# A change to a kernel

A Trainium2 kernel in raw Bass. Each change is traced through the code before it is run; then its result is given, and at the end why.

## The kernel

This version passes the check below. Parts that the changes do not touch are left out, as marked.

~~~python
from contextlib import ExitStack
import concourse.bass as bass
from concourse import mybir
F32 = mybir.dt.float32
F32R = mybir.dt.float32r
BF16 = mybir.dt.bfloat16
I32 = mybir.dt.int32
U32 = mybir.dt.uint32
ALU = mybir.AluOpType
ACT = mybir.ActivationFunctionType
AX = mybir.AxisListType
P = 128
LN_EXP = "natural_log_exp_and_others"
def build(nc, x, Wq, Wk, Wkg1, Wkg2, bkg2, Wv, Wg, bg, Wo, ln1_w, ln2_w, W1, W3, W2,
          gate_w, gate_b, fc1_w, fc1_b, fc2_w, fc2_b, alpha, out):
    B, L, D = x.shape
    HK = Wq.shape[1]
    H = 16
    KD = HK // H
    HD = D // H
    MLP = W1.shape[1]
    E, _, F = fc1_w.shape
    T = B * L
    TT = L // P
    KB = D // P
    MB = -(-MLP // P)
    MLAST = MLP - (MB - 1) * P
    FB = F // P
    DB = P // H
# ... lines 30 to 34 left out
    PAIR = 2
    TILE = PAIR * P
    NV = E * FB + 2 * KB + 1
    COLS = T // P + 4 * PAIR
# ... lines 39 to 47 left out
    with ExitStack() as ctx:
# ... lines 49 to 53 left out
        def sem(name):
            return ctx.enter_context(nc.semaphore(name))
        ring = [psum("ring0", [P, L]), psum("ring1", [P, L])]
        mix_ps = psum("mix_ps", [P, TT, D])
        up_ps = [psum("up0_ps", [P, L]), psum("up1_ps", [P, L])]
# ... lines 59 to 71 left out
        def s1(name, shape, dt=F32):
            return sb(name, shape, dt, one)
        xin = s1("xin", [P, TT, D])
# ... lines 75 to 104 left out
        y_keep = s1("y_keep", [P, TT, D])
        x_keep = s1("x_keep", [P, TT, D])
        x1x = s1("x1x", [P, TT, D])
        gate_sb = s1("gate_sb", [P, KB, E])
        gb_bc = s1("gb_bc", [P, E])
        al_bc = s1("al_bc", [P, E])
        earlier = s1("earlier", [P, P], BF16)
        ones_bf = s1("ones_bf", [P, P], BF16)
# ... lines 113 to 122 stand in the diff
        logit = s1("logit", [P, TT, E])
        top = s1("top", [P, TT, 8])
        topi = s1("topi", [P, TT, 8], U32)
        topf = s1("topf", [P, TT, 2])
        chosen = s1("chosen", [P, 2, TT, E])
        picked = s1("picked", [P, 2, TT, E])
        mask = s1("mask", [P, TT, E], BF16)
# ... lines 130 to 139 stand in the diff
        over = s1("over", [P, E, T // TILE])
# ... lines 141 to 153 left out
        o_sb = s1("o_sb", [P, TT, H, HD])
        o_sq = s1("o_sq", [P, TT, H, HD])
        ogT = [s1(f"ogT{i}", [P, KB, L], F32R) for i in range(2)]
        x1 = s1("x1", [P, TT, D])
# ... lines 158 to 200 left out
        w_mlp = sem("w_mlp")
# ... lines 202 to 207 left out
        y_ready = sem("y_ready")
# ... lines 209 to 227 left out
        v_lo = sem("v_lo")
# ... lines 229 to 235 stand in the diff
        qs_ready = sem("qs_ready")
        qs_used = sem("qs_used")
        o_copied = sem("o_copied")
# ... lines 239 to 247 left out
        x1_ready = sem("x1_ready")
        x1x_ready = sem("x1x_ready")
        x1_squares = sem("x1_squares")
# ... lines 251 to 265 left out
        ln2_stat = sem("ln2_stat")
# ... lines 267 to 271 left out
        x3T_ps = sem("x3T_ps")
# ... lines 273 to 278 stand in the diff
        slot_ps = sem("slot_ps")
        record_ready = sem("record_ready")
# ... lines 281 to 318 left out
        def late(eng, s, v):
            if not (isinstance(v, int) and v <= 0):
                settled(eng, s, v)
        def settled(eng, s, v):
            eng.wait_ge(s, v)
            if not isinstance(v, int):
                eng.sem_inc(passed[eng.engine], 1)
# ... lines 326 to 332 left out
        def _(sp):
# ... lines 334 to 354 left out
            sp.dma_start(raw_2[0:MLAST, MB - 1, :], W2[(MB - 1) * P:MLP, :]).then_inc(ld_w2, 16)
            sp.dma_start(b2_bc[:], fc2_b.partition_broadcast(P)).then_inc(ld_small, 16)
            sp.wait_ge(pads_set, 4)
            sp.dma_start(table_view, fill[:]).then_inc(filled, 16)
            def store(b):
                settled(sp, x2_ready, 2 * (b + 1))
# ... lines 361 to 374 stand in the diff
                if e == 0:
                    sp.wait_ge(qs_used, HD * B)
                else:
                    sp.wait_ge(ew1_split, e)
                sp.dma_start(raw_e1[:], fc1_w[e].rearrange("(k p) n -> p k n", p=P)).then_inc(ld_e1, 16)
# ... lines 380 to 386 left out
        def _(pool):
# ... lines 388 to 395 left out
            nc.gpsimd.affine_select(out=ident[:], in_=ident[:], compare_op=ALU.not_equal, fill=1.0, base=0,
                                    pattern=[[-1, P]], channel_multiplier=1).then_inc(const_ready, 1)
            nc.gpsimd.affine_select(out=spread_f[:].rearrange("p j (h k) -> p j h k", k=KD),
                                    in_=spread_f[:].rearrange("p j (h k) -> p j h k", k=KD),
                                    compare_op=ALU.is_equal, fill=0.0, base=0,
                                    pattern=[[-H, DB], [-1, H], [0, KD]], channel_multiplier=1).then_inc(const_ready, 1)
            nc.gpsimd.affine_select(out=gather_k[:], in_=gather_k[:], compare_op=ALU.is_ge, fill=0.0, base=0,
                                    pattern=[[-KD, H]], channel_multiplier=1).then_inc(const_ready, 1)
            pool.wait_ge(const_ready, 3)
            nc.gpsimd.affine_select(out=gather_k[:], in_=gather_k[:], compare_op=ALU.is_ge, fill=0.0, base=KD - 1,
                                    pattern=[[KD, H]], channel_multiplier=-1).then_inc(const_ready, 1)
            nc.gpsimd.affine_select(out=earlier[:], in_=earlier[:], compare_op=ALU.is_gt, fill=0.0, base=0,
                                    pattern=[[1, P]], channel_multiplier=-1).then_inc(const_ready, 1)
            nc.gpsimd.iota(eight[:], pattern=[[1, E]], base=0, channel_multiplier=0,
# ... lines 410 to 428 stand in the diff
                    settled(pool, q_ready, b + 1)
                late(pool, qs_used, HD * b + d - 1)
                nc.gpsimd.tensor_tensor(qs[d % 2][:], state[d % 2][:], q_sb[:], ALU.mult).then_inc(qs_ready, 1)
            def write_records(b):
                settled(pool, record_ready, b + 1)
                pool.wait_ge(filled, 16)
                for k in range(2):
                    for t in range(TT):
                        nc.gpsimd.indirect_dma_start(
                            out=table_dram, out_offset=bass.IndirectOffsetOnAxis(ap=where[:, k, t:t + 1], axis=0),
# ... lines 439 to 457 stand in the diff
                    settled(pool, xt_ready, i)
                nc.gpsimd.tensor_copy(row_in[:], table[:, bass.ds(PAIR * i, PAIR), 0]).then_inc(row_in_ready, 1)
                settled(pool, row_in_ready, i + 1)
# ... lines 461 to 497 left out
            settled(pool, gathered, 16 * PAIR * (last + 4))
            settled(pool, added, 16 * PAIR * (last + 1))
        @block.tensor
        def _(pe):
# ... lines 502 to 514 stand in the diff
                for kb in range(KB):
# ... lines 516 to 526 left out
                for kb in range(KB):
# ... lines 528 to 533 stand in the diff
                        if isinstance(b, int) and b == 0:
# ... lines 535 to 552 left out
            def spread_v(b, d):
                if d < 2:
                    pe.wait_ge(g_ready, 2 * b + d + 1)
                else:
                    pe.wait_ge(kv_ready, HD * b + d - 1)
                if d == 0 and isinstance(b, int) and b == 0:
                    pe.wait_ge(spread_ready, 1)
                m, j = divmod(d, DB)
                nc.tensor.matmul(ring[d % 2][:], spread[:, j, :], vT[0][:, m, :], start=True, stop=False)
                nc.tensor.matmul(ring[d % 2][:], spread[:, j, :], vT[1][:, m, :],
                                 start=False, stop=True).then_inc(vrep_ps, 1)
            def sum_keys(b, d):
# ... lines 565 to 584 stand in the diff
                    for kb in range(KB):
                        last = product(res_ps[:, t, :], [z[:, kb, t * P:(t + 1) * P] for z in ogT],
                                       [w[:, kb, :] for w in wo], kb == 0, kb == KB - 1)
                    last.then_inc(wo_ps, 1)
            def mlp_in(b):
                pe.wait_ge(zn2_ready, TT * (b + 1))
                for kb in range(KB):
                    for t in range(TT):
                        last = nc.tensor.transpose(up_ps[kb][:, t * P:(t + 1) * P], zn2[:, t, kb * P:(kb + 1) * P], ident[:])
                    last.then_inc(zn2T_ps, 1)
                pe.wait_ge(zn2T_lo, KB * (b + 1))
# ... lines 596 to 609 left out
            def mlp_down(b, f):
                pe.wait_ge(hT_lo, MB * b + f + 1)
                if f == 0:
                    pe.wait_ge(x1_ready, 2 * (b + 1))
                K = P if f < MB - 1 else MLAST
                for t in range(TT):
                    last = product(res_ps[:, t, :], [z[0:K, t * P:(t + 1) * P] for z in hT[f % 2]],
# ... lines 617 to 649 stand in the diff
                    if d % 2 == 0:
                        mlp_up(b, f)
                    else:
                        mlp_gate(b, f)
                        if f >= 1:
# ... lines 655 to 677 stand in the diff
            def turn(i, first=False):
# ... lines 679 to 721 left out
        def _(act):
# ... lines 723 to 725 left out
            def attn_norm(b):
                act.wait_ge(ln_var, TT * (b + 1))
                nc.scalar.activation(small[:, 0, :], mv[:, :, 1], ACT.Ln, bias=eps[:, 0:1]).then_inc(ln_rstd, 1)
                act.wait_ge(ln_rstd, 3 * b + 1)
                nc.scalar.activation(small[:, 1, :], small[:, 0, :], ACT.Exp, scale=-1.0).then_inc(ln_rstd, 1)
                nc.scalar.activation(small[:, 2, :], small[:, 0, :], ACT.Exp, scale=-0.5).then_inc(ln_rstd, 1)
                act.wait_ge(ln_ms, b + 1)
# ... lines 733 to 743 stand in the diff
                late(act, qs_ready, HD * b)
                nc.scalar.copy(q_sb[:], ring[1][:]).then_inc(q_ready, 1)
                act.wait_ge(z_ps, b + 1)
                late(act, lsig_ready, b)
                nc.scalar.activation(soft[:], ring[0][:], ACT.Abs, bias=cols[:, BK_C:BK_C + 1]).then_inc(z_abs, 1)
                act.wait_ge(z_abs, b + 1)
                nc.scalar.activation(soft[:], soft[:], ACT.Exp, scale=-1.0).then_inc(z_exp, 1)
# ... lines 751 to 753 left out
                late(act, kv_ready, HD * b)
                nc.scalar.mul(k_sb[:], ring[1][:], SCALE).then_inc(k_ready, 1)
# ... lines 756 to 761 stand in the diff
            def head_norm(b):
                act.wait_ge(gn_var, b + 1)
                nc.scalar.activation(o_sum[:, 2], o_sum[:, 1], ACT.Ln, scale=1.0 / HD, bias=eps[:, 0:1]).then_inc(gn_ln, 1)
                act.wait_ge(gn_ln, b + 1)
                nc.scalar.activation(o_sum[:, 3], o_sum[:, 2], ACT.Exp, scale=-0.5).then_inc(gn_rstd, 1)
            def out_proj(b):
                for kb in range(KB):
                    act.wait_ge(ogT_ps, KB * b + kb + 1)
# ... lines 770 to 778 stand in the diff
                for kb in range(KB):
                    act.wait_ge(zn2T_ps, KB * b + kb + 1)
                    nc.scalar.activation(ogT[0][:, kb, :], up_ps[kb][:], ACT.Copy,
                                         scale=cols[:, LN2_C + kb:LN2_C + kb + 1]).then_inc(zn2T_hi, 1)
            def silu_gate(b):
                act.wait_ge(g_ready, 2 * (b + 1))
                late(act, og_ready, b)
                nc.scalar.activation(silu_g[:], g_sb[:], ACT.Silu).then_inc(silu_ready, 1)
            def mlp(b, f):
                act.wait_ge(h1_ps, MB * b + f + 1)
                if f > 0:
                    act.wait_ge(prod_ready, MB * b + f)
                nc.scalar.activation(act1[:], up_ps[0][:], ACT.Silu).then_inc(act1_ready, 1)
                act.wait_ge(prod_ready, MB * b + f + 1)
# ... lines 793 to 811 stand in the diff
                if i == 1:
                    act.wait_ge(pads_set, 2)
                nc.scalar.copy(w[0][:], raw[:]).then_inc(w_mlp_hi, 1)
# ... lines 815 to 837 stand in the diff
            def gelu(i, e, first=False):
# ... lines 839 to 865 left out
        def _(dve):
# ... lines 867 to 872 left out
            def attn_norm(b):
                dve.wait_ge(ld_x, 16 * (b + 1))
                for t in range(TT):
                    V.bn_stats(stats[:, t, :], xin[:, t, :]).then_inc(ln_stat, 1)
                for t in range(TT):
                    settled(dve, ln_stat, TT * b + t + 1)
                    V.bn_aggr(mv[:, t, :], stats[:, t, :]).then_inc(ln_var, 1)
# ... lines 880 to 886 stand in the diff
                dve.wait_ge(ln_rms, 2 * b + 2)
                late(dve, znT_ps, KB * b)
                for t in range(TT):
                    dve.wait_ge(y_ready, TT * b + t + 1)
                    V.tensor_scalar(zn[:, t, :], y[:, t, :], small[:, 5, t:t + 1], None, ALU.mult).then_inc(zn_ready, 1)
            def attn_split(b):
                for kb in range(KB):
# ... lines 894 to 906 stand in the diff
            def attn_gate(b):
                late(dve, silu_ready, b)
                for m in range(2):
                    dve.wait_ge(g_ps, 2 * b + m + 1)
                    V.tensor_tensor(g_sb[:, 2 * m:2 * m + 2, :], ring[m][:].rearrange("p (t d) -> p t d", d=D),
                                    bg_bc[:].unsqueeze(1).broadcast_to([P, 2, D]), ALU.add).then_inc(g_ready, 1)
            def scan(b, d):
                n = HD * b + d
                dve.wait_ge(vrep_ps, n + 1)
                if d == 0:
                    dve.wait_ge(k_ready, b + 1)
                    dve.wait_ge(decay_ready, b + 1)
                late(dve, state_ready, n - 1)
                V.tensor_tensor(kv[d % 2][:], ring[d % 2][:], k_sb[:], ALU.mult).then_inc(kv_ready, 1)
# ... lines 921 to 945 stand in the diff
                dve.wait_ge(gn_chain, 4 * b + 4)
                V.tensor_tensor(o3, o3, over_d(sm[:, 3]), ALU.mult).then_inc(og_ready, 1)
            def out_proj(b):
                for kb in range(KB):
# ... lines 950 to 960 stand in the diff
                dve.wait_ge(x1_ready, 2 * (b + 1))
                for t in range(TT):
                    V.tensor_scalar(zn2[:, t, :], x1[:, t, :], rms[:, 1, t:t + 1], None, ALU.mult).then_inc(zn2_ready, 1)
                for kb in range(KB):
                    dve.wait_ge(zn2T_hi, KB * b + kb + 1)
                    V.scalar_tensor_tensor(ogT[1][:, kb, :], up_ps[kb][:], cols[:, LN2_C + kb:LN2_C + kb + 1],
                                           ogT[0][:, kb, :].bitcast(F32), ALU.mult, ALU.subtract).then_inc(zn2T_lo, 1)
            def mlp(b, f):
                dve.wait_ge(act1_ready, MB * b + f + 1)
                dve.wait_ge(h3_ps, MB * b + f + 1)
                late(dve, hT_lo, MB * b + f)
                V.tensor_tensor(prod[:], up_ps[1][:], act1[:], ALU.mult).then_inc(prod_ready, 1)
                dve.wait_ge(hT_hi, MB * b + f + 1)
                V.tensor_tensor(hT[f % 2][1][:], prod[:], hT[f % 2][0][:].bitcast(F32), ALU.subtract).then_inc(hT_lo, 1)
            def residual(b):
                dve.wait_ge(hT_used, MB * (b + 1))
                dve.wait_ge(x1x_ready, b + 1)
                late(dve, x2_stored, 16 * b)
# ... lines 979 to 1047 stand in the diff
            dve.wait_ge(ld_qk, 48)
            V.tensor_copy(wqk[0][:], raw_qk[:]).then_inc(split_raw, 1)
            kg1_in = raw_kg1[:].unsqueeze(2).broadcast_to([P, KB, P // LOWRANK, LOWRANK])
# ... lines 1051 to 1062 left out
            V.tensor_copy(wg[0][:], raw_g[:]).then_inc(split_raw, 1)
            dve.wait_ge(split_raw, 4)
# ... lines 1065 to 1071 stand in the diff
                scan(0, d)
                if d in (3, 6, 9):
# ... lines 1074 to 1103 stand in the diff
            V.tensor_tensor(over[:], up_ps[1][:, 0:E].unsqueeze(2).broadcast_to([P, E, T // TILE]),
                            tile_steps[:].unsqueeze(1).broadcast_to([P, E, T // TILE]), ALU.is_gt).then_inc(bounds_chain, 1)
            dve.wait_ge(bounds_chain, 2)
            V.tensor_reduce(tiles_f[:], over[:], AX.X, ALU.add).then_inc(bounds_chain, 1)
            dve.wait_ge(bounds_chain, 3)
            V.tensor_scalar(tiles_f[:], tiles_f[:], float(MIN_TILES), None, ALU.max).then_inc(bounds_chain, 1)
# ... lines 1110 to 1198 left out
~~~

## The check

Each version is built for the chip and then run in the instruction-level simulator with its race detector on. The run must end, and the outputs must be finite and agree with the reference within bounds. A version can fail by a data race, a semaphore race, a deadlock, NaN or inf, wrong values, a read of memory that it has not written, or a refusal by the build. The simulator fills memory that was never written with NaN and refuses most reads of bytes that still belong to an earlier tile. The race detector takes semaphore waits and drains, with what follows from them, as order. Queue order serves between TensorE's matmuls and transposes, except in the row-tile case below; on another engine it does not order a compute instruction's write after an earlier compute instruction's read, whatever the distance. It also counts as data races, when nothing orders them, two engines on one PSUM bank and 32-partition quadrant, reads included; two matmuls from different row tiles of one tiling mode into one bank and quadrant; and two Pool instructions in which different Q7 cores both read or both write the same 16 partitions, the cores being counted from each operand's start partition. A wait on an engine's compute instruction covers its earlier compute instructions. Most reads of SBUF or PSUM bytes last written under another tensor's name are refused, padding included.

## Change 1, to the kernel above

~~~diff
--- before.py
+++ after.py
@@ -113,10 +113,9 @@
         eight = s1("eight", [P, E])
         token_id = s1("token_id", [P, T // P], I32)
         tile_steps = s1("tile_steps", [P, T // TILE])
-        first_slot = s1("first_slot", [P, E])
+        first_number = s1("first_number", [P, E])
         o_sum = s1("o_sum", [P, 4, TT, H])
         rms = s1("rms", [P, 2, TT])
-        x1_sq = s1("x1_sq", [P, D])
         stats2 = s1("stats2", [P, TT, 6])
         mv2 = s1("mv2", [P, TT, 2])
         small2 = s1("small2", [P, 2, TT])
@@ -130,10 +129,11 @@
         taken = s1("taken", [P, E])
         taken_t = s1("taken_t", [P, E])
         taken_bf = s1("taken_bf", [P, E], BF16)
-        score = s1("score", [P, 6, TT])
-        pos = s1("pos", [P, 3, 2, TT])
+        scores = s1("scores", [P, 6, TT])
+        number = s1("number", [P, TT, E])
+        numbered = s1("numbered", [P, 2, TT, E])
+        pos = s1("pos", [P, 2, TT])
         pos_i = s1("pos_i", [P, 3, 2, TT], I32)
-        pos_f = s1("pos_f", [P, 2, 2, TT])
         where = s1("where", [P, 2, TT], I32)
         record = s1("record", [P, 2, TT, 4], I32)
         fill = s1("fill", [P, E * COLS, 4], I32)
@@ -229,7 +229,8 @@
         g_ps = sem("g_ps")
         g_ready = sem("g_ready")
         silu_ready = sem("silu_ready")
-        kept = sem("kept")
+        kept_y = sem("kept_y")
+        kept_x = sem("kept_x")
         vrep_ps = sem("vrep_ps")
         kv_ready = sem("kv_ready")
         state_ready = sem("state_ready")
@@ -273,6 +274,8 @@
         x3T_ready = sem("x3T_ready")
         gate_ps = sem("gate_ps")
         route_chain = sem("route_chain")
+        logits_read = sem("logits_read")
+        number_read = sem("number_read")
         score_diff = sem("score_diff")
         score_exp = sem("score_exp")
         mask_ready = sem("mask_ready")
@@ -361,14 +364,26 @@
                 sp.dma_start(out_tiles[:, bass.ds(TT * b, TT), :], x2[:]).then_inc(x2_stored, 16)
                 settled(sp, x3_ready, TT * (b + 1))
                 sp.dma_start(normed_tiles[:, bass.ds(TT * b, TT), :], x3[:]).then_inc(x3_stored, 16)
+            def keep(b):
+                settled(sp, y_ready, TT * (b + 1))
+                late(sp, x1_ready, 2 * b)
+                sp.dma_start(y_keep[:], y[:]).then_inc(kept_y, 16)
+                late(sp, x1x_ready, b)
+                sp.dma_start(x_keep[:], xin[:]).then_inc(kept_x, 16)
             def load(b):
-                settled(sp, kept, 2 * b)
+                settled(sp, kept_x, 16 * b)
                 settled(sp, zn_ready, TT * b)
                 sp.dma_start(xin[:], x_tiles[:, bass.ds(TT * b, TT), :]).then_inc(ld_x, 16)
+            keep(0)
             load(1)
-            with sp.Fori(0, B - 2) as b:
+            keep(1)
+            load(2)
+            with sp.Fori(0, B - 3) as b:
                 store(b)
-                load(b + 2)
+                keep(b + 2)
+                load(b + 3)
+            store(B - 3)
+            keep(B - 1)
             store(B - 2)
             store(B - 1)
             for e in range(E):
@@ -410,19 +425,13 @@
                            allow_small_or_imprecise_dtypes=True).then_inc(const_ready, 1)
             nc.gpsimd.iota(tile_steps[:], pattern=[[TILE, T // TILE]], base=0, channel_multiplier=0,
                            allow_small_or_imprecise_dtypes=True).then_inc(const_ready, 1)
-            nc.gpsimd.iota(first_slot[:], pattern=[[COLS, E]], base=0, channel_multiplier=0,
+            nc.gpsimd.iota(first_number[:], pattern=[[COLS * P, E]], base=0, channel_multiplier=0,
                            allow_small_or_imprecise_dtypes=True).then_inc(const_ready, 1)
             nc.gpsimd.iota(token_id[:], pattern=[[P, T // P]], base=0, channel_multiplier=1).then_inc(const_ready, 1)
             nc.gpsimd.memset(record[:], 0).then_inc(const_ready, 1)
             nc.gpsimd.memset(fill[:], 0).then_inc(pads_set, 1)
             pool.wait_ge(pads_set, 3)
             nc.gpsimd.memset(fill[:, :, 1:2], NOWHERE).then_inc(pads_set, 1)
-            def keep(b):
-                settled(pool, y_ready, TT * (b + 1))
-                late(pool, x1_ready, 2 * b)
-                nc.gpsimd.tensor_copy(y_keep[:], y[:]).then_inc(kept, 1)
-                late(pool, x1x_ready, b)
-                nc.gpsimd.tensor_copy(x_keep[:], xin[:]).then_inc(kept, 1)
             def query(b, d):
                 settled(pool, state_ready, HD * b + d + 1)
                 if d == 0:
@@ -439,19 +448,17 @@
                             in_=record[:, k, t, :], in_offset=None).then_inc(recorded, 16)
             def residual(b):
                 settled(pool, x1_ready, 2 * (b + 1))
-                settled(pool, kept, 2 * (b + 1))
+                settled(pool, kept_x, 16 * (b + 1))
                 late(pool, x2_ready, 2 * b)
                 nc.gpsimd.tensor_tensor(x1x[:], x1[:], x_keep[:], ALU.add).then_inc(x1x_ready, 1)
-            keep(0)
             for d in range(HD):
                 query(0, d)
+            residual(0)
             with pool.Fori(0, B - 1) as b:
-                residual(b)
-                keep(b + 1)
                 for d in range(HD):
                     query(b + 1, d)
                 write_records(b)
-            residual(B - 1)
+                residual(b + 1)
             write_records(B - 1)
             def fetch(i, first=False):
                 if not first:
@@ -502,13 +509,14 @@
             pe.wait_ge(ld_vec, 64)
             pe.wait_ge(const_ready, 9)
             nc.tensor.transpose(up_ps[0][:, 0:NV], vec_rows[:], ident[0:NV, 0:NV]).then_inc(vecT_ps, 1)
-            def attn_in(b):
+            def zn_turn(b):
                 pe.wait_ge(zn_ready, TT * (b + 1))
                 for kb in range(KB):
                     late(pe, kv_ready, HD * b)
                     for t in range(TT):
                         last = nc.tensor.transpose(ring[kb][:, t * P:(t + 1) * P], zn[:, t, kb * P:(kb + 1) * P], ident[:])
                     last.then_inc(znT_ps, 1)
+            def attn_in(b):
                 pe.wait_ge(znT_lo, KB * (b + 1))
                 if isinstance(b, int) and b == 0:
                     pe.wait_ge(w_attn, 2)
@@ -528,6 +536,7 @@
                     last = product(ring[1][:], [w[:, 1, kb, :] for w in wqk], [z[:, kb, :] for z in znT],
                                    kb == 0, kb == KB - 1)
                 last.then_inc(k_ps, 1)
+            def values(b):
                 for m in range(2):
                     if m == 0:
                         pe.wait_ge(z_min, b + 1)
@@ -565,20 +574,22 @@
                 pe.wait_ge(qs_ready, HD * b + d + 1)
                 if d == 0:
                     late(pe, o_copied, 2 * b)
+                    late(pe, number_read, b - 1)
                 for t in range(TT):
                     last = nc.tensor.matmul(mix_ps[:, t, d * H:(d + 1) * H], qs[d % 2][:, t * P:(t + 1) * P],
                                             gather_k[:], start=True, stop=True)
                 last.then_inc(qs_used, 1)
-            def out_proj(b):
+            def out_turn(b):
                 pe.wait_ge(og_ready, b + 1)
                 for kb in range(KB):
                     if kb == 0:
-                        late(pe, record_ready, b)
+                        late(pe, logits_read, b)
                     for t in range(TT):
                         last = nc.tensor.transpose(
                             up_ps[kb][:, t * P:(t + 1) * P],
                             o_sb[:, t].rearrange("p h d -> p (h d)")[:, kb * P:(kb + 1) * P], ident[:])
                     last.then_inc(ogT_ps, 1)
+            def out_proj(b):
                 pe.wait_ge(ogT_lo, KB * (b + 1))
                 late(pe, x2_ready, 2 * b)
                 for t in range(TT):
@@ -617,33 +628,30 @@
                                    [w[0:K, f, :] for w in w2], f == 0 and t % 2 == 0, f == MB - 1,
                                    skip_group_check=True)
                 last.then_inc(hT_used, 1)
-            def route(b):
+            def x3_turn(b):
                 pe.wait_ge(x3_ready, TT * (b + 1))
                 pe.wait_ge(prod_ready, MB * (b + 1))
                 for kb in range(KB):
                     for t in range(TT):
                         last = nc.tensor.transpose(up_ps[kb][:, t * P:(t + 1) * P], x3[:, t, kb * P:(kb + 1) * P], ident[:])
                     last.then_inc(x3T_ps, 1)
+            def gate(b):
                 pe.wait_ge(x3T_ready, KB * (b + 1))
                 for t in range(TT):
                     for kb in range(KB):
                         last = nc.tensor.matmul(up_ps[0][:, t * E:(t + 1) * E], x3T[:, kb, t * P:(t + 1) * P],
                                                 gate_sb[:, kb, :], start=kb == 0, stop=kb == KB - 1)
                 last.then_inc(gate_ps, 1)
+            def slots(b):
                 pe.wait_ge(mask_ready, 2 * b + 1)
-                for t in range(TT):
-                    dst = up_ps[1][:, t * E:(t + 1) * E]
+                pe.wait_ge(o_copied, 2 * min(b + 2, B) if isinstance(b, int) else 2 * (b + 2))
+                for t in range(TT):
+                    dst = mix_ps[:, 0, t * E:(t + 1) * E]
                     nc.tensor.matmul(dst, earlier[:], mask[:, t, :], start=True, stop=False)
                     for t2 in range(t):
                         nc.tensor.matmul(dst, ones_bf[:], mask[:, t2, :], start=False, stop=False)
                     last = nc.tensor.matmul(dst, ones_bf[:], taken_bf[:], start=False, stop=True)
                 last.then_inc(slot_ps, 1)
-            attn_in(0)
-            for d in range(HD):
-                spread_v(0, d)
-                if d >= 1:
-                    sum_keys(0, d - 1)
-            sum_keys(0, HD - 1)
             def ffn_step(b, d):
                 f = d // 2
                 if f < MB:
@@ -655,23 +663,53 @@
                             mlp_down(b, f - 1)
                 elif d == 2 * MB:
                     mlp_down(b, MB - 1)
-            pe.wait_ge(w_mlp, 4)
-            with pe.Fori(0, B - 1) as b:
-                attn_in(b + 1)
-                out_proj(b)
-                mlp_in(b)
+            def scan_and_mlp(b):
                 for d in range(HD):
                     spread_v(b + 1, d)
                     if d >= 1:
                         sum_keys(b + 1, d - 1)
                     ffn_step(b, d)
+            zn_turn(0)
+            attn_in(0)
+            values(0)
+            for d in range(HD):
+                spread_v(0, d)
+                if d >= 1:
+                    sum_keys(0, d - 1)
+            zn_turn(1)
+            sum_keys(0, HD - 1)
+            attn_in(1)
+            values(1)
+            pe.wait_ge(w_mlp, 4)
+            out_turn(0)
+            out_proj(0)
+            mlp_in(0)
+            with pe.Fori(0, B - 2) as b:
+                scan_and_mlp(b)
+                zn_turn(b + 2)
                 sum_keys(b + 1, HD - 1)
-                route(b)
+                x3_turn(b)
+                attn_in(b + 2)
+                gate(b)
+                values(b + 2)
+                out_turn(b + 1)
+                slots(b)
+                out_proj(b + 1)
+                mlp_in(b + 1)
+            scan_and_mlp(B - 2)
+            sum_keys(B - 1, HD - 1)
+            x3_turn(B - 2)
+            gate(B - 2)
+            out_turn(B - 1)
+            slots(B - 2)
             out_proj(B - 1)
             mlp_in(B - 1)
             for d in range(HD):
                 ffn_step(B - 1, d)
-            route(B - 1)
+            x3_turn(B - 1)
+            gate(B - 1)
+            pe.wait_ge(number_read, B - 1)
+            slots(B - 1)
             pe.wait_ge(mask_ready, 2 * B)
             pe.wait_ge(record_ready, B)
             nc.tensor.matmul(up_ps[1][:, 0:E], ones_bf[:], taken_bf[:], start=True, stop=True).then_inc(count_ps, 1)
@@ -733,11 +771,12 @@
                 nc.scalar.activation(small[:, 4, :], small[:, 3, :], ACT.Ln, bias=eps[:, 0:1]).then_inc(ln_rms, 1)
                 act.wait_ge(ln_rms, 2 * b + 1)
                 nc.scalar.activation(small[:, 5, :], small[:, 4, :], ACT.Exp, scale=-0.5).then_inc(ln_rms, 1)
-            def attn_in(b):
+            def zn_high(b):
                 for kb in range(KB):
                     act.wait_ge(znT_ps, KB * b + kb + 1)
                     nc.scalar.activation(znT[0][:, kb, :], ring[kb][:], ACT.Copy,
                                          scale=cols[:, LN1_C + kb:LN1_C + kb + 1]).then_inc(znT_hi, 1)
+            def attn_in(b):
                 act.wait_ge(kg1_ps, b + 1)
                 nc.scalar.copy(kg1_sb[:], ring[0][0:LOWRANK, :]).then_inc(kg1_ready, 1)
                 act.wait_ge(q_ps, b + 1)
@@ -756,6 +795,7 @@
                 act.wait_ge(lsig_ready, b + 1)
                 late(act, state_ready, HD * b)
                 nc.scalar.activation(decay[:], lsig[:], ACT.Exp, scale=1.0 / NORMALIZER).then_inc(decay_ready, 1)
+            def values(b):
                 for m in range(2):
                     act.wait_ge(v_ps, 2 * b + m + 1)
                     nc.scalar.copy(vT[0][:, m, :], ring[m][:]).then_inc(v_hi, 1)
@@ -770,9 +810,9 @@
                     nc.scalar.copy(ogT[0][:, kb, :], up_ps[kb][:]).then_inc(ogT_hi, 1)
                 act.wait_ge(x1_ready, 2 * (b + 1))
                 for t in range(TT):
-                    nc.scalar.activation(x1_sq[:], x1[:, t, :], ACT.Square,
+                    nc.scalar.activation(o_sq[:, t].rearrange("p h d -> p (h d)"), x1[:, t, :], ACT.Square,
                                          accum_out=rms[:, 0, t:t + 1]).then_inc(x1_squares, 1)
-                    act.wait_ge(x1_squares, TT * b + t + 1)
+                act.wait_ge(x1_squares, TT * (b + 1))
                 nc.scalar.activation(rms[:, 1, :], rms[:, 0, :], ACT.Ln, scale=1.0 / D, bias=eps[:, 0:1]).then_inc(rms_ln, 1)
                 act.wait_ge(rms_ln, b + 1)
                 nc.scalar.activation(rms[:, 1, :], rms[:, 1, :], ACT.Exp, scale=-0.5).then_inc(rms_ready, 1)
@@ -793,19 +833,23 @@
                 if f >= 2:
                     act.wait_ge(hT_used, MB * b + f - 1)
                 nc.scalar.copy(hT[f % 2][0][:], prod[:]).then_inc(hT_hi, 1)
-            def route(b):
+            def route_norm(b):
                 act.wait_ge(ln2_var, TT * (b + 1))
                 nc.scalar.activation(small2[:, 0, :], mv2[:, :, 1], ACT.Ln, bias=eps[:, 0:1]).then_inc(ln2_ln, 1)
                 act.wait_ge(ln2_ln, b + 1)
                 nc.scalar.activation(small2[:, 1, :], small2[:, 0, :], ACT.Exp, scale=-0.5).then_inc(ln2_rstd, 1)
+            def x3_copy(b):
                 for kb in range(KB):
                     act.wait_ge(x3T_ps, KB * b + kb + 1)
                     nc.scalar.copy(x3T[:, kb, :], up_ps[kb][:]).then_inc(x3T_ready, 1)
+            def score(b):
                 act.wait_ge(score_diff, b + 1)
-                nc.scalar.activation(score[:, 1, :], score[:, 0, :], ACT.Exp).then_inc(score_exp, 1)
+                nc.scalar.activation(scores[:, 1, :], scores[:, 0, :], ACT.Exp).then_inc(score_exp, 1)
             nc.scalar.preload_act_table_set(LN_EXP)
             attn_norm(0)
+            zn_high(0)
             attn_in(0)
+            values(0)
             silu_gate(0)
             for i, (raw, w, ld, n) in enumerate([(raw_o, wo, ld_o, 16), (raw_1, w1, ld_w1, 16), (raw_3, w3, ld_w3, 16)]):
                 act.wait_ge(ld, n)
@@ -815,23 +859,42 @@
             act.wait_ge(ld_w2, 32)
             nc.scalar.copy(w2[0][:, 0:MB - 1, :], raw_2[:, 0:MB - 1, :])
             nc.scalar.copy(w2[0][0:MLAST, MB - 1, :], raw_2[0:MLAST, MB - 1, :]).then_inc(w_mlp_hi, 1)
-            with act.Fori(0, B - 1) as b:
-                nc.scalar.preload_act_table_set(LN_EXP)
-                attn_norm(b + 1)
-                head_norm(b)
-                attn_in(b + 1)
-                out_proj(b)
+            nc.scalar.preload_act_table_set(LN_EXP)
+            attn_norm(1)
+            zn_high(1)
+            attn_in(1)
+            head_norm(0)
+            values(1)
+            out_proj(0)
+            with act.Fori(0, B - 2) as b:
                 silu_gate(b + 1)
                 for f in range(MB):
                     mlp(b, f)
                 nc.scalar.preload_act_table_set(LN_EXP)
-                route(b)
+                attn_norm(b + 2)
+                route_norm(b)
+                zn_high(b + 2)
+                x3_copy(b)
+                attn_in(b + 2)
+                head_norm(b + 1)
+                values(b + 2)
+                score(b)
+                out_proj(b + 1)
+            silu_gate(B - 1)
+            for f in range(MB):
+                mlp(B - 2, f)
+            nc.scalar.preload_act_table_set(LN_EXP)
+            route_norm(B - 2)
+            x3_copy(B - 2)
             head_norm(B - 1)
+            score(B - 2)
             out_proj(B - 1)
             for f in range(MB):
                 mlp(B - 1, f)
             nc.scalar.preload_act_table_set(LN_EXP)
-            route(B - 1)
+            route_norm(B - 1)
+            x3_copy(B - 1)
+            score(B - 1)
             def x_high(i):
                 act.wait_ge(xT_ps, i + 1)
                 nc.scalar.copy(xT[0][:], ring[0][:].rearrange("p (k t) -> p k t", k=KB)).then_inc(xT_hi, 1)
@@ -880,7 +943,7 @@
                 dve.wait_ge(ln_rstd, 3 * b + 2)
                 V.tensor_tensor(small[:, 3, :], mv[:, :, 1], small[:, 1, :], ALU.mult).then_inc(ln_ms, 1)
                 dve.wait_ge(ln_rstd, 3 * b + 3)
-                late(dve, kept, 2 * b)
+                late(dve, kept_y, 16 * b)
                 for t in range(TT):
                     V.tensor_scalar(y[:, t, :], xin[:, t, :], mv[:, t, 0:1], small[:, 2, t:t + 1],
                                     ALU.subtract, ALU.mult).then_inc(y_ready, 1)
@@ -894,13 +957,15 @@
                     dve.wait_ge(znT_hi, KB * b + kb + 1)
                     V.scalar_tensor_tensor(znT[1][:, kb, :], ring[kb][:], cols[:, LN1_C + kb:LN1_C + kb + 1],
                                            znT[0][:, kb, :].bitcast(F32), ALU.mult, ALU.subtract).then_inc(znT_lo, 1)
-            def attn_decay(b):
+            def decay_min(b):
                 dve.wait_ge(z_abs, b + 1)
                 late(dve, decay_ready, b)
                 V.tensor_scalar(lsig[:], ring[0][:], cols[:, BK_C:BK_C + 1], 0.0, ALU.add, ALU.min).then_inc(z_min, 1)
+            def decay_log(b):
                 dve.wait_ge(z_ln, b + 1)
                 dve.wait_ge(z_min, b + 1)
                 V.tensor_tensor(lsig[:], lsig[:], soft[:], ALU.subtract).then_inc(lsig_ready, 1)
+            def v_low(b):
                 for m in range(2):
                     dve.wait_ge(v_hi, 2 * b + m + 1)
                     V.tensor_tensor(vT[1][:, m, :], ring[m][:], vT[0][:, m, :].bitcast(F32), ALU.subtract).then_inc(v_lo, 1)
@@ -921,25 +986,28 @@
                 dve.wait_ge(kv_ready, n + 1)
                 late(dve, qs_ready, n - 1)
                 V.tensor_tensor_scan(state[d % 2][:], decay[:], kv[d % 2][:], 0.0, ALU.mult, ALU.add).then_inc(state_ready, 1)
-            def head_norm(b):
+            o3 = o_sb[:].rearrange("p t h d -> p (t h) d")
+            sq3 = o_sq[:].rearrange("p t h d -> p (t h) d")
+            sm = o_sum[:].rearrange("p c t h -> p c (t h)")
+            def over_d(v):
+                return v.unsqueeze(2).broadcast_to([P, TT * H, HD])
+            def take_heads(b):
                 dve.wait_ge(qs_used, HD * (b + 1))
                 late(dve, ogT_ps, KB * b)
                 for m in range(2):
                     V.tensor_copy(o_sb[:, 2 * m:2 * m + 2].rearrange("p t h d -> p t d h"),
                                   mix_ps[:, 2 * m:2 * m + 2, :].rearrange("p t (d h) -> p t d h", h=H)).then_inc(o_copied, 1)
                 dve.wait_ge(o_copied, 2 * (b + 1))
-                o3 = o_sb[:].rearrange("p t h d -> p (t h) d")
-                sq3 = o_sq[:].rearrange("p t h d -> p (t h) d")
-                sm = o_sum[:].rearrange("p c t h -> p c (t h)")
-                def over_d(v):
-                    return v.unsqueeze(2).broadcast_to([P, TT * H, HD])
                 V.tensor_reduce(sm[:, 0], o3, AX.X, ALU.add).then_inc(gn_chain, 1)
                 dve.wait_ge(gn_chain, 4 * b + 1)
                 V.scalar_tensor_tensor(o3, over_d(sm[:, 0]), -1.0 / HD, o3, ALU.mult, ALU.add).then_inc(gn_chain, 1)
+            def head_var(b):
                 dve.wait_ge(gn_chain, 4 * b + 2)
+                late(dve, x1_squares, TT * b)
                 V.tensor_tensor(sq3, o3, o3, ALU.mult).then_inc(gn_chain, 1)
                 dve.wait_ge(gn_chain, 4 * b + 3)
                 V.tensor_reduce(sm[:, 1], sq3, AX.X, ALU.add).then_inc(gn_var, 1)
+            def head_scale(b):
                 dve.wait_ge(silu_ready, b + 1)
                 V.tensor_tensor(o3, o3, silu_g[:].rearrange("p t (h d) -> p (t h) d", d=HD), ALU.mult).then_inc(gn_chain, 1)
                 dve.wait_ge(gn_rstd, b + 1)
@@ -950,11 +1018,12 @@
                     dve.wait_ge(ogT_hi, KB * b + kb + 1)
                     V.tensor_tensor(ogT[1][:, kb, :], up_ps[kb][:], ogT[0][:, kb, :].bitcast(F32),
                                     ALU.subtract).then_inc(ogT_lo, 1)
+            def residual_1(b):
                 late(dve, x1x_ready, b)
                 for m in range(2):
                     dve.wait_ge(wo_ps, TT * b + 2 * m + 2)
                     if m == 0:
-                        dve.wait_ge(kept, 2 * b + 1)
+                        dve.wait_ge(kept_y, 16 * (b + 1))
                     V.tensor_tensor(x1[:, 2 * m:2 * m + 2, :], res_ps[:, 2 * m:2 * m + 2, :],
                                     y_keep[:, 2 * m:2 * m + 2, :], ALU.add).then_inc(x1_ready, 1)
                 dve.wait_ge(rms_ready, b + 1)
@@ -979,69 +1048,78 @@
                 for m in range(2):
                     V.tensor_tensor(x2[:, 2 * m:2 * m + 2, :], res_ps[:, 2 * m:2 * m + 2, :],
                                     x1x[:, 2 * m:2 * m + 2, :], ALU.add).then_inc(x2_ready, 1)
-            RC = 34
-            def route(b):
-                c = [0]
-                def link(ins):
-                    c[0] += 1
-                    ins.then_inc(route_chain, 1)
-                    settled(dve, route_chain, RC * b + c[0])
+            RC = 28
+            def need(b, n):
+                settled(dve, route_chain, RC * b + n)
+            def route_norm(b):
                 dve.wait_ge(x2_ready, 2 * (b + 1))
                 for t in range(TT):
                     V.bn_stats(stats2[:, t, :], x2[:, t, :]).then_inc(ln2_stat, 1)
-                for t in range(TT):
-                    settled(dve, ln2_stat, TT * b + t + 1)
+                settled(dve, ln2_stat, TT * (b + 1))
+                for t in range(TT):
                     V.bn_aggr(mv2[:, t, :], stats2[:, t, :]).then_inc(ln2_var, 1)
+            def route_x3(b):
                 dve.wait_ge(ln2_rstd, b + 1)
                 late(dve, x3_stored, 16 * b)
                 for t in range(TT):
                     V.tensor_scalar(x3[:, t, :], x2[:, t, :], mv2[:, t, 0:1], small2[:, 1, t:t + 1],
                                     ALU.subtract, ALU.mult).then_inc(x3_ready, 1)
+            def choose(b):
                 dve.wait_ge(gate_ps, b + 1)
-                link(V.tensor_tensor(logit[:], up_ps[0][:, 0:TT * E].rearrange("p (t e) -> p t e", e=E),
-                                     gb_bc[:].unsqueeze(1).broadcast_to([P, TT, E]), ALU.add))
-                for t in range(TT):
-                    link(V.max(top[:, t, :], logit[:, t, :]))
-                for t in range(TT):
-                    link(V.max_index(topi[:, t, :], top[:, t, :], logit[:, t, :]))
-                V.tensor_tensor(score[:, 0, :], top[:, :, 1], top[:, :, 0], ALU.subtract).then_inc(score_diff, 1)
-                link(V.tensor_copy(topf[:], topi[:, :, 0:2]))
+                V.tensor_tensor(logit[:], up_ps[0][:, 0:TT * E].rearrange("p (t e) -> p t e", e=E),
+                                gb_bc[:].unsqueeze(1).broadcast_to([P, TT, E]), ALU.add).then_inc(logits_read, 1)
+                settled(dve, logits_read, b + 1)
+                for t in range(TT):
+                    V.max(top[:, t, :], logit[:, t, :]).then_inc(route_chain, 1)
+                need(b, 4)
+                for t in range(TT):
+                    V.max_index(topi[:, t, :], top[:, t, :], logit[:, t, :]).then_inc(route_chain, 1)
+                V.tensor_tensor(scores[:, 0, :], top[:, :, 1], top[:, :, 0], ALU.subtract).then_inc(score_diff, 1)
+                need(b, 8)
+                V.tensor_copy(topf[:], topi[:, :, 0:2]).then_inc(route_chain, 1)
+                need(b, 9)
                 for k in range(2):
-                    link(V.tensor_tensor(chosen[:, k], eight[:].unsqueeze(1).broadcast_to([P, TT, E]),
-                                         topf[:, :, k:k + 1].broadcast_to([P, TT, E]), ALU.is_equal))
+                    V.tensor_tensor(chosen[:, k], eight[:].unsqueeze(1).broadcast_to([P, TT, E]),
+                                    topf[:, :, k:k + 1].broadcast_to([P, TT, E]), ALU.is_equal).then_inc(route_chain, 1)
+                need(b, 11)
                 V.tensor_tensor(mask[:], chosen[:, 0], chosen[:, 1], ALU.add).then_inc(mask_ready, 1)
+                V.tensor_tensor(picked[:], chosen[:], al_bc[:].unsqueeze(1).unsqueeze(1).broadcast_to([P, 2, TT, E]),
+                                ALU.mult).then_inc(route_chain, 1)
+            def place(b):
                 dve.wait_ge(score_exp, b + 1)
-                link(V.tensor_scalar(score[:, 2, :], score[:, 1, :], 1.0, None, ALU.add))
-                link(V.reciprocal(score[:, 2, :], score[:, 2, :]))
-                link(V.tensor_tensor(score[:, 3, :], score[:, 1, :], score[:, 2, :], ALU.mult))
-                link(V.tensor_tensor(picked[:], chosen[:],
-                                     al_bc[:].unsqueeze(1).unsqueeze(1).broadcast_to([P, 2, TT, E]), ALU.mult))
-                link(V.tensor_reduce(score[:, 4:6, :], picked[:], AX.X, ALU.add))
+                V.tensor_scalar(scores[:, 2, :], scores[:, 1, :], 1.0, None, ALU.add).then_inc(route_chain, 1)
+                dve.wait_ge(slot_ps, b + 1)
+                V.tensor_tensor(number[:], mix_ps[:, 0, 0:TT * E].rearrange("p (t e) -> p t e", e=E),
+                                first_number[:].unsqueeze(1).broadcast_to([P, TT, E]), ALU.add).then_inc(number_read, 1)
+                need(b, 13)
+                V.reciprocal(scores[:, 2, :], scores[:, 2, :]).then_inc(route_chain, 1)
+                V.tensor_reduce(scores[:, 4:6, :], picked[:], AX.X, ALU.add).then_inc(route_chain, 1)
+                V.tensor_reduce(taken_t[:], mask[:].rearrange("p t e -> p e t"), AX.X, ALU.add).then_inc(route_chain, 1)
+                settled(dve, number_read, b + 1)
+                for k in range(2):
+                    V.tensor_tensor(numbered[:, k], chosen[:, k], number[:], ALU.mult).then_inc(route_chain, 1)
+                need(b, 18)
+                V.tensor_tensor(scores[:, 3, :], scores[:, 1, :], scores[:, 2, :], ALU.mult).then_inc(route_chain, 1)
+                V.tensor_reduce(pos[:], numbered[:], AX.X, ALU.add).then_inc(route_chain, 1)
+                V.tensor_tensor(taken[:], taken[:], taken_t[:], ALU.add).then_inc(route_chain, 1)
                 late(dve, recorded, 16 * 2 * TT * b)
-                link(V.tensor_tensor(record[:, :, :, 2].bitcast(F32), score[:, 2:4, :], score[:, 4:6, :], ALU.mult))
                 for k in range(2):
-                    link(V.tensor_copy(record[:, k, :, 0:2],
-                                       token_id[:, bass.ds(TT * b, TT)].unsqueeze(2).broadcast_to([P, TT, 2])))
-                dve.wait_ge(slot_ps, b + 1)
-                before = up_ps[1][:, 0:TT * E].rearrange("p (t e) -> p t e", e=E)
-                for k in range(2):
-                    link(V.tensor_tensor(picked[:, k], chosen[:, k], before, ALU.mult))
-                link(V.tensor_reduce(pos[:, 0], picked[:], AX.X, ALU.add))
-                for k in range(2):
-                    link(V.tensor_tensor(picked[:, k], chosen[:, k],
-                                         first_slot[:].unsqueeze(1).broadcast_to([P, TT, E]), ALU.mult))
-                link(V.tensor_reduce(pos[:, 1], picked[:], AX.X, ALU.add))
-                link(V.tensor_copy(pos_i[:, 0], pos[:, 0]))
-                link(V.tensor_scalar(pos_i[:, 1], pos_i[:, 0], P - 1, None, ALU.bitwise_and))
-                link(V.tensor_scalar(pos_i[:, 2], pos_i[:, 0], 7, None, ALU.arith_shift_right))
-                link(V.tensor_copy(pos_f[:], pos_i[:, 1:3]))
-                link(V.scalar_tensor_tensor(pos[:, 2], pos_f[:, 0], float(E * COLS), pos[:, 1], ALU.mult, ALU.add))
-                link(V.tensor_tensor(pos[:, 0], pos[:, 2], pos_f[:, 1], ALU.add))
-                V.tensor_copy(where[:], pos[:, 0]).then_inc(record_ready, 1)
-                link(V.tensor_reduce(taken_t[:], mask[:].rearrange("p t e -> p e t"), AX.X, ALU.add))
-                link(V.tensor_tensor(taken[:], taken[:], taken_t[:], ALU.add))
+                    V.tensor_copy(record[:, k, :, 0:2],
+                                  token_id[:, bass.ds(TT * b, TT)].unsqueeze(2).broadcast_to([P, TT, 2])
+                                  ).then_inc(route_chain, 1)
+                need(b, 20)
+                V.tensor_copy(pos_i[:, 0], pos[:]).then_inc(route_chain, 1)
+                V.tensor_tensor(record[:, :, :, 2].bitcast(F32), scores[:, 2:4, :], scores[:, 4:6, :],
+                                ALU.mult).then_inc(route_chain, 1)
+                need(b, 24)
+                V.tensor_scalar(pos_i[:, 1], pos_i[:, 0], P - 1, None, ALU.bitwise_and).then_inc(route_chain, 1)
+                V.tensor_scalar(pos_i[:, 2], pos_i[:, 0], 7, None, ALU.arith_shift_right).then_inc(route_chain, 1)
                 V.tensor_copy(taken_bf[:], taken[:]).then_inc(mask_ready, 1)
-                assert c[0] == RC, c[0]
+                need(b, 27)
+                V.scalar_tensor_tensor(pos[:], pos_i[:, 1], float(E * COLS), pos_i[:, 2], ALU.mult,
+                                       ALU.add).then_inc(route_chain, 1)
+                need(b, 28)
+                V.tensor_copy(where[:], pos[:]).then_inc(record_ready, 1)
             def low_part(w, raw, ready):
                 return V.tensor_tensor(w[1][:], raw, w[0][:].bitcast(F32), ALU.subtract).then_inc(ready, 1)
             attn_norm(0)
@@ -1065,7 +1143,9 @@
             low_part(wg, raw_g[:], w_attn)
             dve.wait_ge(const_ready, 2)
             V.tensor_copy(spread[:], spread_f[:]).then_inc(spread_ready, 1)
-            attn_decay(0)
+            decay_min(0)
+            decay_log(0)
+            v_low(0)
             dve.wait_ge(ld_small, 16 * 6)
             attn_gate(0)
             for d in range(HD):
@@ -1074,30 +1154,70 @@
                     i = (3, 6, 9).index(d)
                     dve.wait_ge(w_mlp_hi, i + 1)
                     low_part([wo, w1, w3][i], [raw_o, raw_1, raw_3][i][:], w_mlp)
+                elif d == 12:
+                    attn_norm(1)
             dve.wait_ge(w_mlp_hi, 4)
             V.tensor_tensor(w2[1][:, 0:MB - 1, :], raw_2[:, 0:MB - 1, :], w2[0][:, 0:MB - 1, :].bitcast(F32), ALU.subtract)
             V.tensor_tensor(w2[1][0:MLAST, MB - 1, :], raw_2[0:MLAST, MB - 1, :],
                             w2[0][0:MLAST, MB - 1, :].bitcast(F32), ALU.subtract).then_inc(w_mlp, 1)
             dve.wait_ge(const_ready, 10)
-            with dve.Fori(0, B - 1) as b:
-                attn_norm(b + 1)
-                head_norm(b)
-                attn_split(b + 1)
-                attn_decay(b + 1)
-                attn_gate(b + 1)
-                out_proj(b)
+            attn_split(1)
+            take_heads(0)
+            decay_min(1)
+            head_var(0)
+            decay_log(1)
+            v_low(1)
+            head_scale(0)
+            attn_gate(1)
+            out_proj(0)
+            residual_1(0)
+            with dve.Fori(0, B - 2) as b:
                 for d in range(HD):
                     scan(b + 1, d)
                     if d % 2 == 1 and d // 2 < MB:
                         mlp(b, d // 2)
-                residual(b)
-                route(b)
-            head_norm(B - 1)
+                    elif d == 2 * MB:
+                        attn_norm(b + 2)
+                    elif d == 2 * MB + 1:
+                        residual(b)
+                        route_norm(b)
+                    elif d == 2 * MB + 2:
+                        route_x3(b)
+                attn_split(b + 2)
+                take_heads(b + 1)
+                decay_min(b + 2)
+                head_var(b + 1)
+                decay_log(b + 2)
+                choose(b)
+                v_low(b + 2)
+                head_scale(b + 1)
+                attn_gate(b + 2)
+                out_proj(b + 1)
+                place(b)
+                residual_1(b + 1)
+            for d in range(HD):
+                scan(B - 1, d)
+                if d % 2 == 1 and d // 2 < MB:
+                    mlp(B - 2, d // 2)
+                elif d == 2 * MB + 1:
+                    residual(B - 2)
+                    route_norm(B - 2)
+                elif d == 2 * MB + 2:
+                    route_x3(B - 2)
+            take_heads(B - 1)
+            head_var(B - 1)
+            choose(B - 2)
+            head_scale(B - 1)
             out_proj(B - 1)
+            place(B - 2)
+            residual_1(B - 1)
             for f in range(MB):
                 mlp(B - 1, f)
             residual(B - 1)
-            route(B - 1)
+            route_norm(B - 1)
+            route_x3(B - 1)
+            choose(B - 1)
+            place(B - 1)
             dve.wait_ge(mask_ready, 2 * B)
             V.memset(taken[:], 1.0).then_inc(bounds_chain, 1)
             dve.wait_ge(count_ps, 1)
~~~

### Trace

1. Hunks in order.
 - Buffers: `first_slot` becomes `first_number`, `x1_sq` goes, `score` becomes `scores`, `number`/`numbered` arrive, `pos` shrinks, `pos_f` goes.
 - Semaphores: `kept` splits into `kept_y`/`kept_x`; `logits_read` and `number_read` are new.
 - SP: `keep` becomes two DMAs, and the loop runs B-3 trips.
 - Pool: `keep` is gone; `residual(b+1)` follows `write_records(b)`; the iota step is `COLS * P`.
 - PE: functions split, loop skewed to B-2 trips; `slots` writes `mix_ps[:, 0, 0:TT*E]` instead of `up_ps[1]`.
 - ACT: same skew; Square writes `o_sq`.
 - DVE: same skew, `RC = 28`, routing chain rewritten.

2. SP keep/load. `keep(0)` waits `y_ready` TT, copies y to `y_keep` (`kept_y` 16), xin to `x_keep` (`kept_x` 16). `load(1)` waits `kept_x` 0+16? The line is `settled(sp, kept_x, 16 * b)` with b=1: 16, so the DMA has read xin. `zn_ready` TT·1 comes after every `y_ready` of block 0, and those instructions read xin. bn_stats of block 0 precede too. Closed. `keep(1)`: `late(x1_ready, 2)` covers DVE's read of `y_keep` in `residual_1(0)`; `late(x1x_ready, 1)` covers Pool's read of `x_keep`. y_keep reader of block b waits `kept_y` 16(b+1). Can `kept_y` be met by mixed increments? keep(b+1) needs x1_ready 2(b+1), which follows the DVE wait on 16(b+1). For `kept_x`, the next DMA follows x1x_ready b+1, after Pool's wait; SP itself waits 16(b+1) in load(b+1) before keep(b+1). Ordered.

3. SP trip counts. Before the loop: keep 0, 1; load 1, 2. load(2) waits `kept_x` 32 and so `x1x_ready` 1. Loop b=0..B-4: store(b), keep(b+2), load(b+3), ending with load(B-1). Then store(B-3), keep(B-1), store(B-2), store(B-1). Every index once. Does DVE's y write for block b+2 have to wait `kept_y` 16(b+2)? `late(dve, kept_y, 16*b)` with argument b+2 gives that. At `attn_norm(1)` on d==12 of the first scan: kept_y 16, from keep(0), free. At `attn_norm(2)` in trip 0: kept_y 32 from keep(1), after x1_ready 2 from `residual_1(0)`, before the loop. ld_x 48 comes from load(2), needing kept_x 32, needing x1x_ready 1, Pool `residual(0)` after the queries of block 0: it waits x1_ready 2. Free.

4. A general trip's SP order: store(b) waits x2_ready 2(b+1) and x3_ready TT(b+1); then keep(b+2) waits y_ready TT(b+3), x1_ready 2(b+2), then x1x_ready b+2; then load(b+3). DVE trip b: attn_norm(b+2) at d=2MB needs ld_x 16(b+3), from load(b+2), in SP trip b-1 after keep(b+1), which needs x1_ready 2(b+1) (DVE trip b-1 end) and x1x_ready b+1 (Pool residual(b)). Pool residual(b) is in Pool trip b-1, after write_records(b-1), whose `record_ready` b comes from `place(b-1)` in DVE trip b-1. Then residual(b) waits `late(x2_ready, 2b)`, DVE residual(b-1), trip b-1. Fine. But DVE attn_norm(b+2) and later scans in trip b need Pool queries(b+1) in trip b, after residual(b): reached. Free.

5. Pool in trip b: query(b+1,d) for all d, write_records(b), residual(b+1). DVE residual(b) in trip b at d=2MB+1 waits `x1x_ready` b+1, i.e. residual(b), before Pool's trip b. Good. Does d reach 2MB+2? HD=D//H; `KB` transposes into `up_ps[kb]` and two `ring` entries imply KB 2, D 256, HD 16. MB is not printed; ffn_step's old `d == 2*MB` works for HD=16, so MB≤7. For MB=7, 2MB+2=16 would never run. The constant is MLP's width, left out. A missing `route_x3` would hang. With D=256 a SwiGLU MLP of 8/3·D = 682 or 683 gives MB=6 with an MLAST remainder; 2MB+2=14. MLAST slicing shows a nonmultiple of 128, consistent with this, but it is not proven.

6. PE–DVE–ACT order in trip b. PE: scan_and_mlp(b), zn_turn(b+2), sum_keys(b+1,HD-1), x3_turn(b), attn_in(b+2), gate(b), values, out_turn(b+1), slots(b), out_proj, mlp_in. zn_turn(b+2) writes ring after `late(kv_ready, HD*(b+2))`, all block b+1 ring reads. zn_ready needs `znT_ps` KB(b+2), previous. attn_norm's ACT half is after the MLP loop: act attn_norm(b+2), route_norm(b), zn_high(b+2), x3_copy(b). DVE attn_norm(b+2) at d=12 waits `ln_rstd`, ACT having done all MLP; MLP f=MB-1 on ACT needs DVE mlp at d=2MB-1, done, hT_hi waits `hT_used`. DVE's last scan before stays supplied. `residual(b)` waits hT_used MB(b+1): PE's mlp_down(b,MB-1) at d=2MB, before which spread_v(12), sum_keys(11). DVE has scanned d=12 and 13 by then. PE at d=12 spread_v waits kv_ready of d=10. Free.

7. DVE after loop: attn_split(b+2) needs znT_hi; take_heads(b+1) needs qs_used HD(b+2): PE sum_keys after zn_turn. decay_min(b+2) needs z_abs, requiring PE attn_in → ACT attn_in. ACT precedes with x3_copy(b) needing x3T_ps: PE x3_turn waits x3_ready (d=14) and prod_ready. PE attn_in waits znT_lo, DVE. Then head_var(b+1), decay_log waits z_ln from ACT attn_in. ACT attn_in ends with decay needing lsig_ready, then head_norm waits gn_var. choose(b) waits gate_ps: PE gate waits x3T_ready, done by ACT before. But PE attn_in(b+2)'s z, k products wait for ACT copies of ring: ACT attn_in does those; k_sb waits `kv_ready HD(b+2)`, done; q_sb waits `qs_ready`, Pool done. v_low(b+2) needs v_hi from ACT values after head_norm. PE values waits z_min. head_scale waits silu_ready b+2: ACT silu_gate(b+1) at loop start. attn_gate(b+2): g_ps; `silu_ready` b+2. out_proj(b+1): out_turn on PE waits og_ready, `late(logits_read, b+1)`. ACT score(b) waits score_diff, before out_proj. place(b) waits score_exp and slot_ps.

8. slots(b) on PE: mask_ready 2b+1 from choose(b); `o_copied` 2(b+2) by take_heads(b+1). It writes mix_ps bank 0, and readers after: `number` read on DVE, then sum_keys(b+2,0) `late(number_read, b+1)`: argument b'-1 with b'=b+2 gives b+1. Good. sum_keys(1,0) gives 0, correct. In the tail, slots(B-2) waits o_copied 2·min(B,B)=2B; slots(B-1) waits min(B+1,B)=2B and number_read B-1 first. Does slots(b+1) need number_read of b? sum_keys between waits it in the loop. taken_bf: slots(b) reads taken_bf written by place(b-1), mask_ready 2b; the wait on 2b+1 covers it. The write of taken_bf's zero lies in left-out lines, unchanged. taken_bf rewritten by place(b) after slot_ps wait: ordered. mask rewritten in choose(b+1) after slot_ps b+1: DVE passed it, and taken_t's read of mask is a DVE read; need(b,…) covers it at 18.

9. PSUM conflicts of mix_ps: is bank 0 shared by t=0 and t=1? D·4=1 KiB, so take_heads m=0 reads bank 0; o_copied covers both. slots' groups at columns t·E: start=True per t in one bank clears bits; each group is complete before the next starts, so sums stand. Afterwards sum_keys use start=True with stop=True. Fine. gate(b) writes up_ps[0] after x3T_ready both; out_turn waits logits_read b+1 for that read. up_ps[1] in out_turn: x3T_ready read by ACT, PE waited KB(b+1) in gate. mlp_in after ogT_lo waits in out_proj. Fine. The end count matmul in up_ps[1] waits later chain items. Fine.

10. The route counts. choose: max 4, max_index 8, topf 9, chosen 10-11, picked 12. place: +1 13, reciprocal 14, reduce 15, taken_t 16, numbered 17-18, scores3 19, pos 20, taken 21, record copies 22-23, pos_i 24, record weight 25, and 26, shift 27, pos 28. RC 28 agrees. `scores[:,0]` reads top, need(b,4) done. The mul of scores 2 needs 14: need 18 covers. numbered waits number_read. pos_i reads pos 20: need(20). Record weight reads scores 3 (19), 4:6 (15): covered by 20. taken_bf reads taken 21: need 24. pos reads pos_i at 27. record_ready fires after need(b,28), covering record 25, 23.

11. Same-engine WAR on DVE: picked(b+1) write versus its reduce 15, covered. pos second write after pos_i's read at 24, covered. `top`, `topi`, `chosen` next trip: number_read/need cover. where(b+1) waits? The `recorded` wait 16·2·TT·b before record covers where too. scores[:,0] next written after ACT's exp: DVE waited score_exp. scores[:,1] rewritten by ACT in score(b+1) after score_diff b+2 issue, which follows need(b,28) and so reads done. `number` rewrite follows numbered 18. logit rewrite: max_index covered. In-place reciprocal uses need(13). mv2 written while ACT reads small: ACT's ln2_ln precedes. stats2 rewritten after bn_aggr: next block's x3 waits ln2_rstd, whose chain waited ln2_var. Closed.

12. Arithmetic and values. Slot number = e·COLS·P + before, all below 2^24: COLS small. Then &127 · E·COLS + >>7: = p·E·COLS + e·COLS + slot/128. The old: (n&127)·E·COLS + e·COLS + n>>7. Equal. `pos_i` int32 inputs to scalar_tensor_tensor with fp32 output: stream elements convert. Operand ordering right. mult of `chosen`·`number` then sum over E: right.

13. o_sq as Square scratch: ACT out_proj(b+1) writes after x1_ready; DVE's sq3 read finished (gn_var, ACT waited it in head_norm). head_var(b) waits `x1_squares` TT·b. Two ACT Squares write different t. rms[:,0,t] separate; earlier rms reads: DVE zn2 reads rms[:,1], rewritten next after x1_ready, DVE later; x1_ready of the next block comes after zn2_ready? The residual_1 of b+1 is issued after zn2 and later DVE work whose waits reach it: zn2T_hi needs zn2_ready through PE. Closed. o_sum[:,1..3] are ordered by gn semaphores.

14. take_heads(b+1) writes o_sb after ogT_ps KB(b+1), PE's reads. sm[:,0] rewrite versus the earlier chain: og waited 4. o3 written at the chain end with gn_chain; head_scale's og_ready. silu_g rewrite by `late(og_ready)`. g_sb written by attn_gate(b+2) after silu_ready b+2. Closed. attn_norm(b+2) writes mv, small while ACT attn_norm reads; mv reads by y done by zn_ready waits. lsig min at decay_min waits decay_ready.

15. decay_min now sits beside `attn_in`'s ACT Abs: z_abs wait precedes it, as before. values(PE) m=0 waits z_min. PE attn_in(1) comes after sum_keys(0,15); ACT reaches attn_in(1) after attn_norm(1). DVE attn_norm(1) at d=12 waits ACT ln_rstd after w2 copies; ACT attends `w_mlp_hi` raw waits, no DVE dependence printed beyond. At prologue k_sb's writes wait kv_ready HD. decay waits state_ready HD. Good. vT high written in values(b+2): its PE readers are spread_v(b+1), preceding PE's v_ps. v_low likewise.

16. x2 and x3: route_x3 at d=14 waits ln2_rstd; ACT does route_norm after attn_norm(b+2), whose ln_ms and ln_rms partners are inside DVE's attn_norm at d=12. Good. residual(b) waits x2_stored 16b: SP store(b-1) at trip b-1 needs x3_ready TT·b, done. SP's keep(b+1) sits after store(b-1), done. res_ps: mlp_down waits x1_ready; out_proj waits x2_ready.

17. SP's fc1 load into raw_e1 waits qs_used HD·B; keep(B-1) and stores precede it, all free. SP tail store(B-3) precedes keep(B-1), needing x2 of B-3, done in trip B-3. Pool residual(B-1) after write_records(B-2) waits place(B-2), which precedes residual_1(B-1) on DVE; x1x_ready B then frees DVE residual(B-1). residual_1(b+1) waits `late(x1x_ready, b+1)`: Pool residual(b), done. Closed.

18. Weighing: no fault found. The riskiest new access is slots(b) in mix_ps bank 0 between heads of adjacent blocks; `o_copied` 2(b+2) and `late(pe, number_read, b - 1)` close it. The remaining doubt is MB against HD and left-out lines. Forecast: this version should pass.

Verdict before the run: it passes the check (chance of passing: 77 in 100).

### Result

The version passed the check.

## Why change 1 passed

A near version failed with a data race:

~~~text
RaceCondition: Single-core race (core 0)
READ(scores) without proper synchronization with prior op WRITE(scores) which is DVE instruction #229, but this READ is only synchronized with DVE instructions through #228.
Prior Instruction I-6132 : DVE Reciprocal out=[dt.float32@scores_set+8:[[24, 128], [1, 4]]] in=[dt.float32@scores_set+8:[[24, 128], [1, 4]]]  update:S[route_chain]++1
Current Instruction I-6139 : DVE TensorTensor out=[dt.float32@scores_set+12:[[24, 128], [1, 4]]] in=[dt.float32@scores_set+4:[[24, 128], [1, 4]], dt.float32@scores_set+8:[[24, 128], [1, 4]]] op=AluOpType.mult  update:S[route_chain]++1
~~~

From that version to this one:

~~~diff
--- before.py
+++ after.py
@@ -1099,6 +1099,6 @@
                 for k in range(2):
                     V.tensor_tensor(numbered[:, k], chosen[:, k], number[:], ALU.mult).then_inc(route_chain, 1)
+                need(b, 18)
                 V.tensor_tensor(scores[:, 3, :], scores[:, 1, :], scores[:, 2, :], ALU.mult).then_inc(route_chain, 1)
-                need(b, 18)
                 V.tensor_reduce(pos[:], numbered[:], AX.X, ALU.add).then_inc(route_chain, 1)
                 V.tensor_tensor(taken[:], taken[:], taken_t[:], ALU.add).then_inc(route_chain, 1)
~~~

The easiest place to break is `place`: the old `link` waited after every chained instruction, and the new code keeps only selected `need(b, n)` waits.

Counting `route_chain` with `TT` 4, `choose` ends at 12. The add of 1.0 is 13, the reciprocal 14, the two reduces 15 and 16, and the `numbered` products 17 and 18. `need(b, 18)` therefore stands before the product into `scores[:, 3, :]`, which reads the reciprocal's output. The later counts fit as well: `pos` is 20, `taken` 21, `pos_i` 24, then 26 and 27, and 28 equals `RC`.

The near version issued that product before `need(b, 18)`. The last wait before it was `settled(dve, number_read, b + 1)`, and the add that raises `number_read` stands directly before the reciprocal. This matches "only synchronized with DVE instructions through #228", with the Reciprocal as #229. The message names the pair: I-6132 writes and I-6139 reads `scores_set+8`.

The deciding rule is that a read after a write on the Vector engine needs a semaphore wait or an explicit drain. The message applies it, and the Trainium skill's VectorE page ("VectorE: DVE Perf Modes") says the pipeline drain does not make such a read safe. The chip itself was not run.

The trace in hindsight. The forecast was right. Step 10 decided it: "The mul of scores 2 needs 14: need 18 covers" is the very wait that the near version had one line too late.

Two slips, in step 11. The first is "mv2 written while ACT reads small": ACT's Ln reads `mv2[:, :, 1]` and writes `small2`; the closing wait through `ln2_rstd` still holds. The second is "next block's x3 waits ln2_rstd": that wait comes after the rewrite of `stats2`, which is ordered by the same block's `route_x3(b)`, issued before `route_norm(b + 1)`.

Step 5 rested on a guess for `MB` (unprinted), step 9 on `D` 256, and step 12 on "COLS small". The pass shows that `route_x3` is reached, which settles step 5's doubt; it also leaves no slot-number error visible on this input.

To carry over. When per-instruction waits on the Vector engine are thinned to a few counted ones, number every increment and check, for each read, that the last wait before it reaches the count of the instruction that wrote the operand.
